# Rebalancing the attention phase: xT high parts and one stack of k rows moved to GpSimd, logits spread over both pairs of a head, context stores regrouped

A Trainium2 kernel in raw Bass, reviewed for correctness before it was run.

## The reference

~~~python
import numpy as np
import jax
import jax.numpy as jnp
def _softmax(x, axis=-1):
    return jax.nn.softmax(x, axis=axis)
def _gelu(x):
    return jax.nn.gelu(x, approximate=True)
def _silu(x):
    return jax.nn.silu(x)
def _sigmoid(x):
    return jax.nn.sigmoid(x)
def _layernorm(x, axis=-1, eps=1e-05):
    m = jnp.mean(x, axis=axis, keepdims=True)
    v = jnp.var(x, axis=axis, keepdims=True)
    return (x - m) / jnp.sqrt(v + eps)
def _scatter_add(tgt, idx, src, axis=0):
    return tgt.at[idx].add(src)
def _segment_sum(src, seg, n):
    return jax.ops.segment_sum(src, seg, n)
kernel_name = 'mk_adj_resnorm_d1_adj_r2_423bc6'
def setup_inputs(seed: int=0):
    np.random.seed(seed)
    _w = jnp.asarray
    def _rec_inputs():
        import jax
        import jax.numpy as jnp
        _gk = jax.random.key(seed)
        x = -0.0001538 + 1 * jax.random.normal(jax.random.fold_in(_gk, 1), (16, 512, 384), jnp.float32)
        _a = jax.random.bernoulli(jax.random.fold_in(_gk, 2), 0.0078125, (16, 512, 512))
        _a = jnp.logical_or(_a, jnp.swapaxes(_a, -1, -2))
        _a = jnp.logical_or(_a, jnp.eye(512, dtype=bool))
        _af = _a.astype(jnp.float32)
        _af = _af * jax.random.uniform(jax.random.fold_in(_gk, 3), (16, 512, 512), jnp.float32, 0.05, 5.06092)
        adj = _af
        return (x, adj)
    x, adj = _rec_inputs()
    def _L0_gnn_setup():
        import jax, jax.numpy as jnp
        import numpy as np
        D_MODEL = 384
        NHEADS = 8
        D_FF = 1536
        B, N = (8, 512)
        EPS = 1e-06
        def _rmsnorm(x, alpha, gamma):
            x = x * jax.lax.rsqrt(jnp.mean(x * x, axis=-1, keepdims=True) + EPS)
            return alpha * x + gamma
        key = jax.random.key(seed)
        ks = jax.random.split(key, 10)
        d, f = (D_MODEL, D_FF)
        s = 1.0 / np.sqrt(d)
        inp = {'x': jax.random.normal(ks[0], (B, N, d), dtype=jnp.float32), 'attn_bias': jax.random.normal(ks[1], (B, N, N), dtype=jnp.float32), 'wq': jax.random.normal(ks[2], (d, d), dtype=jnp.float32) * s, 'bq': jnp.zeros((d,), jnp.float32), 'wk': jax.random.normal(ks[3], (d, d), dtype=jnp.float32) * s, 'bk': jnp.zeros((d,), jnp.float32), 'wv': jax.random.normal(ks[4], (d, d), dtype=jnp.float32) * s, 'bv': jnp.zeros((d,), jnp.float32), 'wo': jax.random.normal(ks[5], (d, d), dtype=jnp.float32) * s, 'bo': jnp.zeros((d,), jnp.float32), 'w1': jax.random.normal(ks[6], (d, f), dtype=jnp.float32) * s, 'b1': jnp.zeros((f,), jnp.float32), 'w2': jax.random.normal(ks[7], (f, d), dtype=jnp.float32) * (1.0 / np.sqrt(f)), 'b2': jnp.zeros((d,), jnp.float32), 'alpha1': jnp.ones((d,), jnp.float32), 'gamma1': jnp.ones((d,), jnp.float32), 'alpha2': jnp.ones((d,), jnp.float32), 'gamma2': jnp.ones((d,), jnp.float32)}
        return inp
    _L0_gnn_all = _L0_gnn_setup()
    _L0_gnn_in = {k: v for k, v in _L0_gnn_all.items() if k in ('wq', 'bq', 'wk', 'bk', 'wv', 'bv', 'wo', 'bo', 'w1', 'b1', 'w2', 'b2', 'alpha1', 'gamma1', 'alpha2', 'gamma2')}
    del _L0_gnn_all
    return {'x': x, 'adj': adj, 'L0_gnn_wq': _L0_gnn_in['wq'], 'L0_gnn_bq': _L0_gnn_in['bq'], 'L0_gnn_wk': _L0_gnn_in['wk'], 'L0_gnn_bk': _L0_gnn_in['bk'], 'L0_gnn_wv': _L0_gnn_in['wv'], 'L0_gnn_bv': _L0_gnn_in['bv'], 'L0_gnn_wo': _L0_gnn_in['wo'], 'L0_gnn_bo': _L0_gnn_in['bo'], 'L0_gnn_w1': _L0_gnn_in['w1'], 'L0_gnn_b1': _L0_gnn_in['b1'], 'L0_gnn_w2': _L0_gnn_in['w2'], 'L0_gnn_b2': _L0_gnn_in['b2'], 'L0_gnn_alpha1': _L0_gnn_in['alpha1'], 'L0_gnn_gamma1': _L0_gnn_in['gamma1'], 'L0_gnn_alpha2': _L0_gnn_in['alpha2'], 'L0_gnn_gamma2': _L0_gnn_in['gamma2']}
def reference(x, adj, L0_gnn_wq, L0_gnn_bq, L0_gnn_wk, L0_gnn_bk, L0_gnn_wv, L0_gnn_bv, L0_gnn_wo, L0_gnn_bo, L0_gnn_w1, L0_gnn_b1, L0_gnn_w2, L0_gnn_b2, L0_gnn_alpha1, L0_gnn_gamma1, L0_gnn_alpha2, L0_gnn_gamma2):
    import jax
    import jax.numpy as jnp
    def _L0_gnn_ref(x, attn_bias, wq, bq, wk, bk, wv, bv, wo, bo, w1, b1, w2, b2, alpha1, gamma1, alpha2, gamma2):
        import jax, jax.numpy as jnp
        import numpy as np
        D_MODEL = 384
        NHEADS = 8
        D_FF = 1536
        B, N = (8, 512)
        EPS = 1e-06
        def _rmsnorm(x, alpha, gamma):
            x = x * jax.lax.rsqrt(jnp.mean(x * x, axis=-1, keepdims=True) + EPS)
            return alpha * x + gamma
        b, n, d = x.shape
        h = NHEADS
        dh = d // h
        scaling = dh ** (-0.5)
        def split_heads(t):
            return t.reshape(b, n, h, dh).transpose(0, 2, 1, 3)
        q = split_heads(x @ wq + bq)
        k = split_heads(x @ wk + bk)
        v = split_heads(x @ wv + bv)
        scores = jnp.einsum('bhqd,bhkd->bhqk', q, k) * scaling
        scores = scores + attn_bias[:, None, :, :]
        attn = jax.nn.softmax(scores, axis=-1)
        ctx = jnp.einsum('bhij,bhjd->bhid', attn, v)
        ctx = ctx.transpose(0, 2, 1, 3).reshape(b, n, d)
        attn_out = ctx @ wo + bo
        x = _rmsnorm(x + attn_out, alpha1, gamma1)
        ff = jax.nn.silu(x @ w1 + b1) @ w2 + b2
        x = _rmsnorm(x + ff, alpha2, gamma2)
        return x
    x = _layernorm(x + _L0_gnn_ref(x, adj, L0_gnn_wq, L0_gnn_bq, L0_gnn_wk, L0_gnn_bk, L0_gnn_wv, L0_gnn_bv, L0_gnn_wo, L0_gnn_bo, L0_gnn_w1, L0_gnn_b1, L0_gnn_w2, L0_gnn_b2, L0_gnn_alpha1, L0_gnn_gamma1, L0_gnn_alpha2, L0_gnn_gamma2), axis=-1)
    return x
_drawn_inputs = setup_inputs
def setup_inputs(seed=0):
    import zlib
    import numpy as np
    out = dict(_drawn_inputs(seed))
    spreads = {'L0_gnn_bq': (0.0, 0.8),
     'L0_gnn_bk': (0.0, 0.8),
     'L0_gnn_bv': (0.0, 0.1),
     'L0_gnn_bo': (0.0, 0.1),
     'L0_gnn_b1': (0.0, 0.34),
     'L0_gnn_b2': (0.0, 0.1),
     'L0_gnn_alpha1': (1.0, 0.2),
     'L0_gnn_gamma1': (1.0, 0.2),
     'L0_gnn_alpha2': (1.0, 0.2),
     'L0_gnn_gamma2': (1.0, 0.2)}
    factors = {}
    for name, (base, spread) in spreads.items():
        noise = np.random.default_rng([zlib.crc32(name.encode()), seed]).standard_normal(out[name].shape)
        drawn = base * np.exp(spread * noise) if base else spread * noise
        out[name] = jnp.asarray(drawn.astype(out[name].dtype))
    for name, factor in factors.items():
        out[name] = (out[name] * factor).astype(out[name].dtype)
    return out
~~~

## The kernel before

This version passed the check below.

Parts that the change does not touch are left out, as marked.

~~~python
from contextlib import ExitStack
import concourse.bass as bass
from concourse import mybir
FP32 = mybir.dt.float32
FP32R = mybir.dt.float32r
ALU = mybir.AluOpType
ACT = mybir.ActivationFunctionType
P = 128
B, N, D = 16, 512, 384
H = 8
DH = D // H
F = 1536
TT = N // P
KT = D // P
JT = F // P
LAST = B - 1
EPS_RMS = 1e-6
EPS_LN = 1e-5
BIG = 3.0e38
DMA = 16
def pieces_of_head(h, first=0, past=DH):
    out, f, end = [], h * DH + first, h * DH + past
    while f < end:
        t = f // P
        n = min(end, (t + 1) * P) - f
        out.append((t, f - t * P, f - h * DH, n))
        f += n
    return out
def heads_of_tile(t):
    return [h for h in range(H) if any(p[0] == t for p in pieces_of_head(h))]
WIDE = 2 * DH + 32
TAIL = 32
TAIL_ROWS = DH - TAIL
GROUP = 32
OWN = 1
COPIED = (0, 2, 3)
HIGH, LOW = 0, 1
STACKS = {"q": [(HIGH, 0, 0, DH), (HIGH, DH, 0, DH), (LOW, 2 * DH, 0, TAIL), (LOW, None, TAIL, DH)],
          "k": [(HIGH, 0, 0, DH), (LOW, DH, 0, DH), (HIGH, 2 * DH, 0, TAIL)]}
assert WIDE == P and OWN * GROUP == TAIL
def stacks_of(kind, t):
    out = []
    for h in heads_of_tile(t):
        for part, row, first, past in STACKS[kind]:
            for tile, src, dim, n in pieces_of_head(h, first, past):
                if tile == t:
                    out.append((h, part, None if row is None else row + dim - first, src, n))
    return out
def tail_heads(t):
    return [h for h in range(H) if pieces_of_head(h, TAIL, DH)[0][0] == t]
LO = 64
V_COLS = LO + DH
ROWS = 16
assert H * ROWS == P and DH == KT * ROWS and LO == DH + ROWS
CTX_PARTS = V_COLS // ROWS
STACK_DMAS = {kind: [len(stacks_of(kind, t)) for t in range(KT)] for kind in "qk"}
PAIRS = 2 * H
AHEAD = 2
SIDE = {1: ["v0", "v1"], 2: ["v2", "v3"], 4: ["k2"], 7: ["q0"], 8: ["k0"], 10: ["q1"], 12: ["k1"], 14: ["q2"]}
XT_AT = {5: (0, 1), 6: (2,)}
PROLOGUE_USES = ["q0", "k0", "q1", "k1", "q2"]
VALUES = ["v0", "v1", "v2", "v3"]
WO_STEPS = ["q0", "k0", "q1", "k1"]
W1_PARTS = 2
W1_ORDER = (0, 3, 1, 2, 4, 5)
W1_AT = {3: 2, 5: 3, 8: 4, 10: 5}
SCALE_AT = {11: (0,), 13: (1,), 14: (2, 3)}
W1_COLS = F // W1_PARTS
PROJECTIONS = [f"{kind}{t}" for t in range(KT) for kind in "qk"]
SHARED_USES = [s for p in range(PAIRS) for s in ([f"pv{(p // 2 - 1) % H}"] if p % 2 else []) + SIDE.get(p, [])]
assert len(SHARED_USES) % 2 == 0
def left_out(step, b):
    if not isinstance(b, int):
        return False
    if b == 0 and step in ("pv7", *VALUES):
        return True
    return b == LAST and step in PROLOGUE_USES
def batch_of(step, b):
    if step == "pv7":
        return b - 1
    return b + 1 if step in PROLOGUE_USES else b
def shared_bank(step, prologue=False):
    return PROLOGUE_USES.index(step) % 2 if prologue else (SHARED_USES.index(step) + 1) % 2
def use_before(step, b):
    at = SHARED_USES.index(step)
# ... lines 86 to 92 left out
def steps_of(p, b, kinds):
    return [(s, s[:-1], int(s[-1])) for s in SIDE.get(p, []) if s[:-1] in kinds and not left_out(s, b)]
def pair_at(b, p):
    return b + p // PAIRS, p % PAIRS // 2, p % 2
def pairs_of(b, p):
    if isinstance(b, int) and not 0 <= b + p // PAIRS < B:
        return []
    return [pair_at(b, p)]
# ... lines 101 to 104 left out
def wait_apart(eng, sem, value, passed):
    if isinstance(value, int):
        wait_past(eng, sem, value)
    else:
        eng.compute_val(value)
        eng.wait_ge(passed, 1)
        eng.wait_ge(sem, value)
class Shared:
    def __init__(self, nc, stack):
        def sb(name, shape, dt=FP32):
            return stack.enter_context(nc.sbuf_tensor(name, shape, dt))
        def sem(name):
            return stack.enter_context(nc.semaphore(name))
# ... lines 118 to 163 left out
        self.x1T_lo_done = sem("x1T_lo_done")
    def store_context(self, sp, ctx_dram, b, h):
        sp.wait_ge(self.ctx_staged, H * b + h + 1)
        sp.dma_start(ctx_dram[b, h * ROWS:(h + 1) * ROWS, :, :].rearrange("r k n -> k r n"),
                     self.ctx_stage[0:V_COLS, h % 2, :]).then_inc(self.ctx_stored[h % 2], DMA)
    def load_x1_rows(self, sp, x, b):
        sp.dma_start(self.x1, x[b].rearrange("(t p) d -> p t d", p=P)).then_inc(self.x1_rows_loaded, DMA)
    def load_context(self, sp, ctx_dram, b):
        sp.dma_start(self.ctx_raw[:, :, :], ctx_dram[b]).then_inc(self.ctx_loaded, DMA)
    def invert_sums(self, dve, b, part):
        dve.wait_ge(self.ctx_loaded, DMA * (b + 1))
# ... lines 175 to 212 left out
    def first_power(self, pool, b, t):
        wait_apart(pool, self.squared1, TT * b + t + 1, self.consts_ready)
        pool.tensor_scalar(self.mean_sq[:, t:t + 1], self.sum_sq[:, t:t + 1], 1.0 / D, EPS_RMS,
                           ALU.mult, ALU.add).then_inc(self.mean1_ready, 1)
# ... lines 217 to 252 left out
def attention_phase(nc, shared, x, xT, adj, wq, bqT, wk, bkT, wv, bvT, wo, bo, w1, b1T, alpha1, gamma1,
                    ctx_dram):
    ctx = ExitStack()
    with ctx:
        def sb(name, shape, dt=FP32):
            return ctx.enter_context(nc.sbuf_tensor(name, shape, dt))
        def pb(name, shape):
            return ctx.enter_context(nc.psum_tensor(name, shape, FP32))
        def sem(name):
            return ctx.enter_context(nc.semaphore(name))
# ... lines 263 to 287 left out
        consts_loaded = sem("consts_loaded")
        xT_loaded = sem("xT_loaded")
        adj_loaded = [sem(f"adj_loaded{i}") for i in range(2)]
        adj_first_loaded = [sem(f"adj_first_loaded{i}") for i in range(2)]
        consts_ready = shared.consts_ready
        w_step = sem("w_step")
        w_ready = {n: sem(f"w{n}_split") for n in "qkv"}
        xT_hi_done = sem("xT_hi_done")
        xT_split = sem("xT_split")
        proj_ready = sem("proj_ready")
        proj_hi = sem("proj_hi")
        proj_lo = sem("proj_lo")
        stacked = {n: [sem(f"{n}_stacked{t}") for t in range(KT)] for n in "qk"}
        tails_copied = sem("tails_copied")
        v_ready = sem("v_ready")
        v_hi_done = sem("v_hi_done")
# ... lines 304 to 321 left out
        def w1_part(i):
            half = 2 * (W1_ORDER.index(i) % 2)
            raw = adj_first[:, half:half + 2, :].rearrange("p t n -> p (t n)")[:, 0:W1_COLS]
            k, cols = i // W1_PARTS, slice(i % W1_PARTS * W1_COLS, (i % W1_PARTS + 1) * W1_COLS)
            return raw, w1[k * P:(k + 1) * P, cols], shared.w1_hi[:, k, cols], shared.w1_lo[:, k, cols]
        x1T_banks = ps_s[0:KT]
        def score_no(b, h, qt):
            return H * TT * b + TT * h + qt + 1
        def ring(h, qt):
            return (TT * h + qt) % 8
        def proj_at(kind, t):
            return PROJECTIONS.index(f"{kind}{t}")
        def proj_no(b, kind, t):
            return 2 * KT * b + proj_at(kind, t) + 1
        def tails_no(b, h):
            return 2 * len(COPIED) * (H * b + h + 1)
        def tail(tile, g):
            return tile[g * GROUP:g * GROUP + TAIL_ROWS]
        def context_at(b, p):
            return pairs_of(b, p - 2) if p % 2 else []
        block = ctx.enter_context(nc.Block())
        @block.sync
        def _(sp):
            def load_xT(b):
                sp.dma_start(xT_raw[:, :, :], xT[b].rearrange("(k p) n -> p k n", p=P)).then_inc(xT_loaded, DMA)
            def load_adj(tile, b, pair, loaded):
                rows = adj[b, 2 * pair * P:2 * (pair + 1) * P, :]
                sp.dma_start(tile, rows.rearrange("(t p) k -> p t k", p=P)).then_inc(loaded, DMA)
            def load_adj_first(b):
                for pair in range(2):
                    load_adj(adj_first[:, 2 * pair:2 * pair + 2, :], b, pair, adj_first_loaded[pair])
            def load_adj_pair(b, pair):
                wait_apart(sp, logits_ready, score_no(b - 1, H - 1, 2 * pair + 1), consts_loaded)
                load_adj(adj_s[:, 2 * pair:2 * pair + 2, :], b, pair, adj_loaded[pair])
            def stack_projection(b, kind, t, earlier):
                if not isinstance(earlier, int) or earlier >= 0:
# ... lines 358 to 360 left out
                for h, part, row, src, n in stacks_of(kind, t):
                    to = tail(tails, OWN)[:, h, :] if row is None else wide_of[kind][row:row + n, h, :]
                    sp.dma_start(to.bitcast(FP32), stage[kind][src:src + n, part, :].bitcast(FP32))\
                        .then_inc(stacked[kind][t], DMA)
# ... lines 365 to 372 left out
            def seam(p):
                if p == 0:
                    sp.wait_ge(xT_split, KT * B)
                    shared.load_x1_rows(sp, x, 0)
                    sp.wait_ge(logits_ready, score_no(LAST, 0, TT - 1))
                    for i in W1_ORDER[0:2]:
                        load_w1(i)
                if p in W1_AT:
                    sp.wait_ge(w1_lo_done, W1_AT[p] - 1)
                    load_w1(W1_ORDER[W1_AT[p]])
                if p == 8:
                    for par in range(2):
                        sp.wait_ge(ctx_stored[par], DMA * H)
                    sp.wait_ge(shared.ctx_split, KT)
                    shared.load_context(sp, ctx_dram, 1)
            def batch(b, last=False):
                for p in range(PAIRS):
                    if p == 0 and not last:
                        sp.wait_ge(xT_split, KT * (b + 1))
                        load_xT(b + 1)
                    if p == 1 and not last:
                        wait_apart(sp, logits_ready, score_no(b, 0, TT - 1), consts_loaded)
                        load_adj_first(b + 1)
                    if last:
                        seam(p)
                    if p == 8 and isinstance(b, int) and b == LAST - 1:
                        load_ahead()
                    if p == 3 and isinstance(b, int) and b == LAST - 1:
                        for par in range(2):
                            sp.wait_ge(ctx_stored[par], DMA * H // 2)
                        sp.wait_ge(wo_split, 1)
                        shared.load_context(sp, ctx_dram, 0)
                    if p == 13 and not last:
                        load_adj_pair(b + 1, 0)
                        load_adj_pair(b + 1, 1)
                    for step, kind, t in steps_of(p - 1, b, "qk"):
                        of = batch_of(step, b)
                        stack_projection(of, kind, t, of - 1)
                    for of, h, _ in context_at(b, p):
                        shared.store_context(sp, ctx_dram, of, h)
            wide = probs[:, :, :].rearrange("p a n -> p (a n)")
            for i, (n, w) in enumerate((("q", wq), ("k", wk), ("v", wv))):
                sp.dma_start(wide[:, i * KT * D:(i + 1) * KT * D].rearrange("p (k n) -> p k n", k=KT),
                             w.rearrange("(k p) n -> p k n", p=P)).then_inc(w_loaded[n], DMA)
                if n == "q":
                    load_xT(0)
                    sp.dma_start(bq_c[:, :], bqT).then_inc(consts_loaded, DMA)
                    sp.dma_start(bk_c[:, :], bkT).then_inc(consts_loaded, DMA)
            load_adj_first(0)
            load_adj(adj_s[:, 2:4, :], 0, 1, adj_loaded[1])
            load_adj(adj_s[:, 0:2, :], 0, 0, adj_loaded[0])
            sp.dma_start(wo_raw, wo.rearrange("(k p) d -> p k d", p=P)).then_inc(wo_loaded, DMA)
            for step in PROLOGUE_USES:
                stack_projection(0, step[0], int(step[1]), -1)
            batch(0)
            with sp.Fori(1, LAST - 1) as b:
                batch(b)
            batch(LAST - 1)
            batch(LAST, last=True)
        @block.gpsimd
        def _(pool):
            def xT_low(b, k):
                wait_apart(pool, xT_hi_done, KT * b + k + 1, consts_ready)
                pool.tensor_tensor(xT_lo[:, k, :], xT_raw[:, k, :], xT_hi[:, k, :].bitcast(FP32),
                                   ALU.subtract).then_inc(xT_split, 1)
            def copy_tails(b, h):
                t = pieces_of_head(h, TAIL, DH)[0][0]
                for kind in "qk":
                    wait_apart(pool, stacked[kind][t], DMA * STACK_DMAS[kind][t] * (b + 1), consts_ready)
                n = tails_no(b, h) - 2 * len(COPIED)
                for g in COPIED:
                    wait_past(pool, tails_copied, n)
                    pool.nop(nofuse=True)
                    pool.tensor_copy(tail(tails, g)[:, h, :], wide_of["k"][TAIL:DH, h, :]).then_inc(tails_copied, 1)
                    pool.wait_ge(tails_copied, n + 1)
                    pool.nop(nofuse=True)
                    pool.tensor_copy(tail(q_tails, g)[:, h, :], tail(tails, OWN)[:, h, g * P:(g + 1) * P])\
                        .then_inc(tails_copied, 1)
                    n += 2
            def behind_tails(b, h):
                pool.wait_ge(tails_copied, tails_no(b, h))
            def split_w1(i):
                raw, _, hi, lo = w1_part(i)
                pool.wait_ge(w1_loaded[i], DMA)
                pool.tensor_copy(hi, raw).then_inc(w1_hi_done, 1)
                pool.wait_ge(w1_hi_done, W1_ORDER.index(i) + 1)
                pool.tensor_tensor(lo, raw, hi.bitcast(FP32), ALU.subtract).then_inc(w1_lo_done, 1)
            def batch(b):
                behind_tails(b, H - 1 - len(tail_heads(KT - 1)))
                for ks in XT_AT.values():
                    for k in ks:
                        xT_low(b + 1, k)
                pool.wait_ge(xT_split, KT * (b + 2))
                for h in tail_heads(KT - 1):
                    copy_tails(b, h)
                for t in range(KT - 1):
                    for h in tail_heads(t):
                        copy_tails(b + 1, h)
            def last_batch():
                pool.wait_ge(proj_ready, proj_no(LAST, "q", 2))
                split_w1(0)
                pool.wait_ge(shared.consts_loaded, 5 * DMA)
                shared.add_bo(pool, 0)
                pool.wait_ge(v_ready, TT * B)
                split_w1(3)
                pool.wait_ge(w1_lo_done, 2)
                copy_tails(LAST, H - 3)
                behind_tails(LAST, H - 3)
                pool.wait_ge(proj_ready, proj_no(LAST, "k", 2))
                split_w1(1)
                pool.wait_ge(w1_lo_done, 3)
# ... lines 484 to 496 left out
                for t in range(1, TT):
                    shared.add_gamma(pool, 0, t)
            pool.memset(v_s[:, :, :, DH:LO].bitcast(FP32), 1.0).then_inc(consts_ready, 1)
            pool.memset(shared.minus_half[:, :], -0.5).then_inc(consts_ready, 1)
            pool.memset(ident[:, :], 0.0).then_inc(consts_ready, 1)
            pool.wait_ge(consts_ready, 3)
            pool.affine_select(out=ident[:, :], in_=ident[:, :], compare_op=ALU.not_equal, fill=1.0,
                               base=0, pattern=[[-1, P]], channel_multiplier=1).then_inc(consts_ready, 1)
            for k in range(KT):
                xT_low(0, k)
            pool.wait_ge(wo_loaded, DMA)
            pool.tensor_copy(shared.wo_hi[:, :, :], wo_raw).then_inc(wo_hi_done, 1)
# ... lines 509 to 518 left out
            batch(LAST - 1)
            behind_tails(LAST, H - 1 - len(tail_heads(KT - 1)))
            shared.divide_context(pool, 0)
            last_batch()
        @block.scalar
        def _(act):
            def project_hi(b, kind, t, bank):
                act.wait_ge(proj_ready, proj_no(b, kind, t))
                if t > 0:
                    act.wait_ge(stacked[kind][t - 1], DMA * STACK_DMAS[kind][t - 1] * (b + 1))
                else:
                    wait_past(act, stacked[kind][KT - 1], DMA * STACK_DMAS[kind][KT - 1] * b)
                bias = bq_c if kind == "q" else bk_c
                nc.scalar.activation(stage[kind][:, 0, :], ps_g[bank][:, :], ACT.Identity,
                                     bias=bias[:, t:t + 1]).then_inc(proj_hi, 1)
            def xT_high(b, k):
                act.wait_ge(xT_loaded, DMA * (b + 1))
                wait_past(act, proj_ready, 2 * KT * b)
                nc.scalar.activation(xT_hi[:, k, :], xT_raw[:, k, :], ACT.Copy).then_inc(xT_hi_done, 1)
            def v_hi(b, kt):
                act.wait_ge(v_ready, TT * b + kt + 1)
                wait_past(act, pv_ready, H * b)
                nc.scalar.activation(v_s[:, kt, :, 0:DH],
                                     ps_g[shared_bank(f"v{kt}")][:, 0:D].rearrange("p (h d) -> p h d", h=H),
                                     ACT.Copy)\
                  .then_inc(v_hi_done, 1)
            def exponent(b, h, qt):
                at = ring(h, qt)
                wait_apart(act, logits_ready, score_no(b, h, qt), consts_ready)
                nc.scalar.activation(probs[:, at, :], probs[:, at, :], ACT.Exp, scale=-1.0,
                                     bias=neg_max[:, at:at + 1]).then_inc(exp_done, 1)
# ... lines 550 to 561 left out
            def context(k):
                if k == 0:
                    act.wait_ge(shared.consts_loaded, 5 * DMA)
                    act.wait_ge(proj_ready, 2 * KT * B)
                shared.context_high(act, xT_hi, 0, k)
            def first_square(p):
                for step in SIDE.get(p - 1, []):
                    if step in WO_STEPS:
                        shared.first_square(act, 0, WO_STEPS.index(step))
# ... lines 571 to 573 left out
            def batch(b, last=False):
                for p in range(PAIRS):
                    h, pair = p // 2, p % 2
                    pT_high(b, h, 2 * pair)
                    pT_high(b, h, 2 * pair + 1)
                    if pair == 0:
                        values_high(b, p)
                    if last:
                        first_square(p)
                    for of, ahead, half in pairs_of(b, p + AHEAD):
                        exponent(of, ahead, 2 * half)
                        exponent(of, ahead, 2 * half + 1)
                    for of, done, _ in context_at(b, p):
                        stage_context(of, done)
                    if pair == 1:
                        values_high(b, p)
                    for step, kind, t in steps_of(p, b, ("q", "k")):
                        project_hi(batch_of(step, b), kind, t, shared_bank(step))
                    for k in XT_AT.get(p, ()):
                        if last:
                            context(k)
                        else:
                            xT_high(b + 1, k)
            for k in range(KT):
                xT_high(0, k)
            act.wait_ge(consts_loaded, 2 * DMA)
            act.wait_ge(consts_ready, 4)
            act.wait_ge(bq_scaled, 1)
            def prologue_hi(step):
                project_hi(0, step[0], int(step[1]), shared_bank(step, prologue=True))
            for step in PROLOGUE_USES[:2]:
                prologue_hi(step)
            for kt in range(TT):
                v_hi(0, kt)
            for step in PROLOGUE_USES[2:-1]:
                prologue_hi(step)
            for qt in range(TT):
                exponent(0, 0, qt)
            prologue_hi(PROLOGUE_USES[-1])
            batch(0)
            with act.Fori(1, LAST) as b:
                batch(b)
            batch(LAST, last=True)
            act.wait_ge(shared.wo_ready, TT)
            for k in range(KT):
                shared.x1T_high(act, x1T_banks[k], 0, k)
            stage_context(LAST, H - 1)
        @block.vector
        def _(dve):
            def project_lo(b, kind, t, bank):
                dve.wait_ge(proj_hi, proj_no(b, kind, t))
                bias = bq_c if kind == "q" else bk_c
                nc.vector.scalar_tensor_tensor(out=stage[kind][:, 1, :], in0=ps_g[bank][:, :],
                                               scalar=bias[:, t:t + 1], in1=stage[kind][:, 0, :].bitcast(FP32),
                                               op0=ALU.add, op1=ALU.subtract).then_inc(proj_lo, 1)
            def v_lo(b, kt):
                dve.wait_ge(v_hi_done, TT * b + kt + 1)
                nc.vector.tensor_tensor(v_s[:, kt, :, LO:V_COLS],
                                        ps_g[shared_bank(f"v{kt}")][:, 0:D].rearrange("p (h d) -> p h d", h=H),
                                        v_s[:, kt, :, 0:DH].bitcast(FP32), ALU.subtract).then_inc(v_lo_done, 1)
            def logits(b, h):
                for qt in range(TT):
                    at, pair = ring(h, qt), qt // 2
                    rows = adj_first[:, qt, :] if h == 0 else adj_s[:, qt, :]
                    wait_apart(dve, scores_ready, score_no(b, h, qt), consts_loaded)
                    if h == 0:
                        wait_apart(dve, adj_first_loaded[pair], DMA * (b + 1), consts_loaded)
                    elif h == 1:
                        wait_apart(dve, adj_loaded[pair], DMA * (b + 1), consts_loaded)
                    wait_apart(dve, transposed, score_no(b, h, qt) - 2 * TT, consts_loaded)
                    nc.vector.tensor_tensor_reduce(out=probs[:, at, :], in0=ps_s[qt][:, :],
                                                   in1=rows, scale=-1.0, scalar=BIG,
                                                   op0=ALU.add, op1=ALU.min,
                                                   accum_out=neg_max[:, at:at + 1]).then_inc(logits_ready, 1)
            def pT_low(b, h, qt):
                dve.wait_ge(pT_hi_done, score_no(b, h, qt))
                nc.vector.tensor_tensor(pT_lo[:, h % 2, qt, :, :].rearrange("p k i -> p (k i)"), ps_t[qt % 2][:, :],
                                        pT_hi[:, h % 2, qt, :, :].rearrange("p k i -> p (k i)").bitcast(FP32),
                                        ALU.subtract).then_inc(pT_lo_done, 1)
            def first_norm(p):
                for step in SIDE.get(p - 1, []):
                    if step in WO_STEPS:
                        t = WO_STEPS.index(step)
                        if t == 0:
                            dve.wait_ge(shared.consts_loaded, 5 * DMA)
                        shared.first_residual(dve, ps_g[shared_bank(step)], 0, t)
                for t in SCALE_AT.get(p, ()):
                    shared.first_scale(dve, 0, t)
            def seam(p):
                if p == 6:
                    dve.wait_ge(shared.consts_loaded, 5 * DMA)
                for k in XT_AT.get(p - 1, ()):
                    shared.context_low(dve, xT_hi, xT_lo, 0, k)
                if p in (10, 12, 15):
                    shared.invert_sums(dve, 1, (10, 12, 15).index(p))
            def batch(b, last=False):
                for p in range(PAIRS):
                    h, pair = p // 2, p % 2
                    pT_low(b, h, 2 * pair)
                    pT_low(b, h, 2 * pair + 1)
                    for step, kind, t in steps_of(p - 1, b, "qk"):
                        project_lo(batch_of(step, b), kind, t, shared_bank(step))
                    if last:
                        first_norm(p)
                        seam(p)
                    for _, _, kt in steps_of(p, b, "v"):
                        v_lo(b, kt)
                    if pair == 0:
                        for of, ahead, _ in pairs_of(b, p + AHEAD):
                            logits(of, ahead)
                    if p in (6, 8, 10, 12) and isinstance(b, int) and b == LAST - 1:
                        shared.invert_sums(dve, 0, (p - 6) // 2)
            wide = probs[:, :, :].rearrange("p a n -> p (a n)")
            steps = 0
            for i, n in enumerate("qkv"):
                w_raw = wide[:, i * KT * D:(i + 1) * KT * D]
                dve.wait_ge(w_loaded[n], DMA)
                if n == "q":
                    nc.vector.tensor_scalar(w_raw, w_raw, DH ** -0.5, None, ALU.mult).then_inc(w_step, 1)
                    steps += 1
                    dve.wait_ge(w_step, steps)
                hi, lo = (w[n][:, :, :].rearrange("p k n -> p (k n)") for w in (w_hi, w_lo))
                nc.vector.tensor_copy(hi, w_raw).then_inc(w_step, 1)
                steps += 1
                dve.wait_ge(w_step, steps)
                nc.vector.tensor_tensor(lo, w_raw, hi.bitcast(FP32), ALU.subtract).then_inc(w_ready[n], 1)
                if n == "k":
                    dve.wait_ge(consts_loaded, 2 * DMA)
                    nc.vector.tensor_scalar(bq_c[:, :], bq_c[:, :], DH ** -0.5, None, ALU.mult)\
                        .then_inc(bq_scaled, 1)
            dve.wait_ge(bq_scaled, 1)
            dve.wait_ge(w_ready["v"], 1)
            def prologue_lo(step):
                project_lo(0, step[0], int(step[1]), shared_bank(step, prologue=True))
            for step in PROLOGUE_USES[:2]:
                prologue_lo(step)
            for kt in range(TT):
                v_lo(0, kt)
            for step in PROLOGUE_USES[2:-1]:
                prologue_lo(step)
            logits(0, 0)
            prologue_lo(PROLOGUE_USES[-1])
            batch(0)
            with dve.Fori(1, LAST - 1) as b:
                batch(b)
            batch(LAST - 1)
            batch(LAST, last=True)
            for k in range(KT):
                shared.x1T_low(dve, x1T_banks[k], 0, k)
        @block.tensor
        def _(pe):
            def wait_for_bank(step, b):
                user, of = use_before(step, b)
                kind, no = user[:-1], int(user[-1])
                if kind == "v":
                    pe.wait_ge(v_lo_done, TT * of + no + 1)
                elif kind == "pv":
                    pe.wait_ge(ctx_staged, H * of + no + 1)
                elif isinstance(of, int) and of == B:
                    pe.wait_ge(shared.resid1_ready, WO_STEPS.index(user) + 1)
                else:
                    pe.wait_ge(proj_lo, proj_no(of, kind, no))
            def three_passes(out, pairs, done, split=None):
                n = 0
                for i, ((a_hi, a_lo), (b_hi, b_lo)) in enumerate(pairs):
                    if split is not None:
                        pe.wait_ge(split, i + 1)
                    for lhsT, rhs in ((a_hi, b_hi), (a_hi, b_lo), (a_lo, b_hi)):
                        last = nc.tensor.matmul(out, lhsT=lhsT, rhs=rhs, start=(n == 0),
                                                stop=(n == 3 * len(pairs) - 1))
                        n += 1
                last.then_inc(done, 1)
# ... lines 746 to 756 left out
            def scores(b, h):
                for t, *_ in pieces_of_head(h):
                    pe.wait_ge(stacked["q"][t], DMA * STACK_DMAS["q"][t] * (b + 1))
                    pe.wait_ge(stacked["k"][t], DMA * STACK_DMAS["k"][t] * (b + 1))
                pe.wait_ge(tails_copied, tails_no(b, h))
                for qt in range(TT):
                    wait_past(pe, logits_ready, score_no(b, h, qt) - TT)
# ... lines 764 to 766 left out
                for qt in range(TT):
# ... lines 768 to 771 left out
                    nc.tensor.matmul(ps_s[qt][:, :], lhsT=q_tail, rhs=k_tail,
                                     start=False, stop=True).then_inc(scores_ready, 1)
            def transpose_probs(b, h, qt):
                pe.wait_ge(exp_done, score_no(b, h, qt))
# ... lines 776 to 804 left out
            def batch(b, last=False):
                for p in range(PAIRS):
# ... lines 807 to 818 left out
                    for step, kind, t in steps_of(p, b, ("q", "k")):
                        wait_for_bank(step, b)
                        of = batch_of(step, b)
                        if t == 0 and kind == "q":
                            pe.wait_ge(xT_split, KT * (of + 1))
                        project(kind, t, shared_bank(step))
                    if last:
# ... lines 826 to 835 left out
            prologue_project(1)
            pe.wait_ge(consts_ready, 4)
            pe.wait_ge(w_ready["v"], 1)
            for kt in range(TT):
# ... lines 840 to 856 left out
def feed_forward_phase(nc, shared, x, ctx_dram, w2, b2, alpha2, gamma2, out):
    ctx = ExitStack()
    with ctx:
        def sb(name, shape, dt=FP32):
            return ctx.enter_context(nc.sbuf_tensor(name, shape, dt))
        def pb(name, shape):
            return ctx.enter_context(nc.psum_tensor(name, shape, FP32))
        def sem(name):
            return ctx.enter_context(nc.semaphore(name))
        BUFS = 3
# ... lines 867 to 922 left out
        JC = JT // 3
        CHUNKS = []
# ... lines 925 to 927 left out
        CHUNK_AT = {2: 0, 7: 1, 10: 2}
        CTX_AT = {4: 0, 5: 1, 6: 2}
        WO_AT = {8: 0, 9: 1, 10: 2, 11: 3}
        block = ctx.enter_context(nc.Block())
        @block.sync
        def _(sp):
# ... lines 934 to 940 left out
            def store(b, t):
                sp.wait_ge(out_ready, TT * b + t + 1)
                sp.dma_start(out[b, t * P:(t + 1) * P, :], z[:, t, :]).then_inc(out_stored, DMA)
            def batch(b, first=False, two_more=True, last=False):
                if two_more and not first:
                    wait_apart(sp, ctx_split, KT * (b + 2), consts_loaded)
# ... lines 947 to 979 left out
        def _(pool):
            def second_power(b, t):
                wait_apart(pool, squared2, TT * b + t + 1, consts_ready)
                pool.tensor_scalar(mean_sq[:, t:t + 1], sum_sq[:, t:t + 1], 1.0 / D, EPS_RMS,
                                   ALU.mult, ALU.add).then_inc(mean2_ready, 1)
# ... lines 985 to 987 left out
            def inverse_std(b, t):
                wait_apart(pool, aggregated, TT * b + t + 1, consts_ready)
                pool.tensor_scalar(var_eps[:, t:t + 1], mean_var[:, t, 1:2], EPS_LN, None, ALU.add)\
                    .then_inc(var_ready, 1)
# ... lines 992 to 994 left out
            def first_norm(b):
# ... lines 996 to 999 left out
                shared.add_gamma(pool, b, TT - 1)
            def batch(b, first=False, two_more=True, last=False):
                if not first:
                    inverse_std(b - 1, TT - 1)
# ... lines 1004 to 1031 left out
        def _(act):
# ... lines 1033 to 1040 left out
            def x1T_high(b, k):
                wait_past(act, up_ready, JT * b)
                shared.x1T_high(act, ps_x[k], b, k)
            def batch(b, first=False, two_more=True, last=False):
                for j in range(JT):
                    act.wait_ge(up_ready, JT * b + j + 1)
# ... lines 1047 to 1075 left out
        def _(dve):
# ... lines 1077 to 1099 left out
            def finish(b, t):
                dve.wait_ge(inv_std_ready, TT * b + t + 1)
                nc.vector.tensor_scalar(z[:, t, :], z[:, t, :], mean_var[:, t, 0:1], inv_std[:, t:t + 1],
                                        ALU.subtract, ALU.mult).then_inc(out_ready, 1)
            def batch(b, first=False, two_more=True, last=False):
                for j in range(JT):
                    dve.wait_ge(h_hi_done, JT * b + j + 1)
# ... lines 1107 to 1153 left out
        def _(pe):
# ... lines 1155 to 1162 left out
            def project_out(b, t):
# ... lines 1164 to 1167 left out
                shared.project_out(ps_x[t % 2], ctx_hi, ctx_lo, t)
            def batch(b, first=False, two_more=True, last=False):
                pe.wait_ge(x1T_lo_done, KT * (b + 1))
                for j in range(JT):
# ... lines 1172 to 1180 left out
                if first:
                    pe.wait_ge(chunk_lo, len(CHUNKS))
                for t in range(TT):
                    wait_past(pe, resid2_ready, TT * b + t + 1 - 2)
# ... lines 1185 to 1202 left out
def transformer_layer(nc, x, xT, adj, wq, bqT, wk, bkT, wv, bvT, wo, bo, w1, b1T, w2, b2,
                      alpha1, gamma1, alpha2, gamma2, out):
    ctx_dram = nc.dram_tensor("ctx_dram", (B, P, CTX_PARTS, N), FP32, kind="Internal").ap()
# ... lines 1206 to 1209 left out
def kernel(x, adj, **layer):
# ... lines 1211 to 1214 left out
    x = _np.asarray(x)
    def per_partition(v, tiles):
        return v.reshape(tiles, -1).T
    def by_rows(v):
# ... lines 1219 to 1229 left out
    for name, a in ins:
        arrays[f"in_{name}"] = _np.ascontiguousarray(a)
        args.append(nc.dram_tensor(f"in_{name}", a.shape, mybir.dt.from_np(a.dtype), kind="ExternalInput").ap())
    args.append(nc.dram_tensor("out_0", (B, N, D), FP32, kind="ExternalOutput").ap())
# ... lines 1234 to 1237 left out
~~~

## The change

The change takes work off ScalarE and the DMA queue in the attention loop. GpSimd now makes both halves of the xT split for later batches, and it copies the first 32 rows of each k head into rows 96 to 127 in place of a stacking DMA. On VectorE the four logits tiles of a head are spread over its two pairs where no q or k projection needs the slot, so that exponents and transposes are fed more evenly. Context stores are issued at the head of the next pair.

~~~diff
--- before.py
+++ after.py
@@ -33,11 +33,12 @@
 TAIL_ROWS = DH - TAIL
 GROUP = 32
 OWN = 1
 COPIED = (0, 2, 3)
+COPIES = 2 * len(COPIED) + 1
 HIGH, LOW = 0, 1
 STACKS = {"q": [(HIGH, 0, 0, DH), (HIGH, DH, 0, DH), (LOW, 2 * DH, 0, TAIL), (LOW, None, TAIL, DH)],
-          "k": [(HIGH, 0, 0, DH), (LOW, DH, 0, DH), (HIGH, 2 * DH, 0, TAIL)]}
+          "k": [(HIGH, 0, 0, DH), (LOW, DH, 0, DH)]}
 assert WIDE == P and OWN * GROUP == TAIL
 def stacks_of(kind, t):
     out = []
     for h in heads_of_tile(t):
@@ -56,15 +57,18 @@
 STACK_DMAS = {kind: [len(stacks_of(kind, t)) for t in range(KT)] for kind in "qk"}
 PAIRS = 2 * H
 AHEAD = 2
 SIDE = {1: ["v0", "v1"], 2: ["v2", "v3"], 4: ["k2"], 7: ["q0"], 8: ["k0"], 10: ["q1"], 12: ["k1"], 14: ["q2"]}
-XT_AT = {5: (0, 1), 6: (2,)}
+CONTEXT_AT = {5: (0, 1), 6: (2,)}
 PROLOGUE_USES = ["q0", "k0", "q1", "k1", "q2"]
 VALUES = ["v0", "v1", "v2", "v3"]
 WO_STEPS = ["q0", "k0", "q1", "k1"]
 W1_PARTS = 2
 W1_ORDER = (0, 3, 1, 2, 4, 5)
 W1_AT = {3: 2, 5: 3, 8: 4, 10: 5}
+LOGITS_AT = []
+for p in range(0, PAIRS, 2):
+    LOGITS_AT += [range(TT), ()] if any(s[0] in "qk" for s in SIDE.get(p, [])) else [range(0, 2), range(2, TT)]
 SCALE_AT = {11: (0,), 13: (1,), 14: (2, 3)}
 W1_COLS = F // W1_PARTS
 PROJECTIONS = [f"{kind}{t}" for t in range(KT) for kind in "qk"]
 SHARED_USES = [s for p in range(PAIRS) for s in ([f"pv{(p // 2 - 1) % H}"] if p % 2 else []) + SIDE.get(p, [])]
@@ -333,9 +337,9 @@
             return PROJECTIONS.index(f"{kind}{t}")
         def proj_no(b, kind, t):
             return 2 * KT * b + proj_at(kind, t) + 1
         def tails_no(b, h):
-            return 2 * len(COPIED) * (H * b + h + 1)
+            return COPIES * (H * b + h + 1)
         def tail(tile, g):
             return tile[g * GROUP:g * GROUP + TAIL_ROWS]
         def context_at(b, p):
             return pairs_of(b, p - 2) if p % 2 else []
@@ -386,8 +390,10 @@
                     sp.wait_ge(shared.ctx_split, KT)
                     shared.load_context(sp, ctx_dram, 1)
             def batch(b, last=False):
                 for p in range(PAIRS):
+                    for of, h, _ in context_at(b, p - 1):
+                        shared.store_context(sp, ctx_dram, of, h)
                     if p == 0 and not last:
                         sp.wait_ge(xT_split, KT * (b + 1))
                         load_xT(b + 1)
                     if p == 1 and not last:
@@ -407,10 +413,8 @@
                         load_adj_pair(b + 1, 1)
                     for step, kind, t in steps_of(p - 1, b, "qk"):
                         of = batch_of(step, b)
                         stack_projection(of, kind, t, of - 1)
-                    for of, h, _ in context_at(b, p):
-                        shared.store_context(sp, ctx_dram, of, h)
             wide = probs[:, :, :].rearrange("p a n -> p (a n)")
             for i, (n, w) in enumerate((("q", wq), ("k", wk), ("v", wv))):
                 sp.dma_start(wide[:, i * KT * D:(i + 1) * KT * D].rearrange("p (k n) -> p k n", k=KT),
                              w.rearrange("(k p) n -> p k n", p=P)).then_inc(w_loaded[n], DMA)
@@ -428,21 +432,32 @@
             with sp.Fori(1, LAST - 1) as b:
                 batch(b)
             batch(LAST - 1)
             batch(LAST, last=True)
+            for of, h, _ in context_at(LAST, PAIRS - 1):
+                shared.store_context(sp, ctx_dram, of, h)
         @block.gpsimd
         def _(pool):
             def xT_low(b, k):
                 wait_apart(pool, xT_hi_done, KT * b + k + 1, consts_ready)
                 pool.tensor_tensor(xT_lo[:, k, :], xT_raw[:, k, :], xT_hi[:, k, :].bitcast(FP32),
                                    ALU.subtract).then_inc(xT_split, 1)
+            def xT_split_both(b, k):
+                wait_apart(pool, xT_loaded, DMA * (b + 1), consts_ready)
+                wait_past(pool, proj_ready, 2 * KT * b)
+                pool.nop(nofuse=True)
+                pool.tensor_copy(xT_hi[:, k, :], xT_raw[:, k, :]).then_inc(xT_hi_done, 1)
+                xT_low(b, k)
             def copy_tails(b, h):
                 t = pieces_of_head(h, TAIL, DH)[0][0]
                 for kind in "qk":
                     wait_apart(pool, stacked[kind][t], DMA * STACK_DMAS[kind][t] * (b + 1), consts_ready)
-                n = tails_no(b, h) - 2 * len(COPIED)
+                n = tails_no(b, h) - COPIES + 1
+                wait_past(pool, tails_copied, n - 1)
+                pool.nop(nofuse=True)
+                pool.tensor_copy(wide_of["k"][2 * DH:WIDE, h, :], wide_of["k"][0:TAIL, h, :]).then_inc(tails_copied, 1)
                 for g in COPIED:
-                    wait_past(pool, tails_copied, n)
+                    pool.wait_ge(tails_copied, n)
                     pool.nop(nofuse=True)
                     pool.tensor_copy(tail(tails, g)[:, h, :], wide_of["k"][TAIL:DH, h, :]).then_inc(tails_copied, 1)
                     pool.wait_ge(tails_copied, n + 1)
                     pool.nop(nofuse=True)
@@ -458,11 +473,10 @@
                 pool.wait_ge(w1_hi_done, W1_ORDER.index(i) + 1)
                 pool.tensor_tensor(lo, raw, hi.bitcast(FP32), ALU.subtract).then_inc(w1_lo_done, 1)
             def batch(b):
                 behind_tails(b, H - 1 - len(tail_heads(KT - 1)))
-                for ks in XT_AT.values():
-                    for k in ks:
-                        xT_low(b + 1, k)
+                for k in range(KT):
+                    xT_split_both(b + 1, k)
                 pool.wait_ge(xT_split, KT * (b + 2))
                 for h in tail_heads(KT - 1):
                     copy_tails(b, h)
                 for t in range(KT - 1):
@@ -588,13 +602,11 @@
                     if pair == 1:
                         values_high(b, p)
                     for step, kind, t in steps_of(p, b, ("q", "k")):
                         project_hi(batch_of(step, b), kind, t, shared_bank(step))
-                    for k in XT_AT.get(p, ()):
-                        if last:
+                    if last:
+                        for k in CONTEXT_AT.get(p, ()):
                             context(k)
-                        else:
-                            xT_high(b + 1, k)
             for k in range(KT):
                 xT_high(0, k)
             act.wait_ge(consts_loaded, 2 * DMA)
             act.wait_ge(consts_ready, 4)
@@ -630,10 +642,10 @@
                 dve.wait_ge(v_hi_done, TT * b + kt + 1)
                 nc.vector.tensor_tensor(v_s[:, kt, :, LO:V_COLS],
                                         ps_g[shared_bank(f"v{kt}")][:, 0:D].rearrange("p (h d) -> p h d", h=H),
                                         v_s[:, kt, :, 0:DH].bitcast(FP32), ALU.subtract).then_inc(v_lo_done, 1)
-            def logits(b, h):
-                for qt in range(TT):
+            def logits(b, h, tiles=range(TT)):
+                for qt in tiles:
                     at, pair = ring(h, qt), qt // 2
                     rows = adj_first[:, qt, :] if h == 0 else adj_s[:, qt, :]
                     wait_apart(dve, scores_ready, score_no(b, h, qt), consts_loaded)
                     if h == 0:
@@ -661,9 +673,9 @@
                     shared.first_scale(dve, 0, t)
             def seam(p):
                 if p == 6:
                     dve.wait_ge(shared.consts_loaded, 5 * DMA)
-                for k in XT_AT.get(p - 1, ()):
+                for k in CONTEXT_AT.get(p - 1, ()):
                     shared.context_low(dve, xT_hi, xT_lo, 0, k)
                 if p in (10, 12, 15):
                     shared.invert_sums(dve, 1, (10, 12, 15).index(p))
             def batch(b, last=False):
@@ -677,11 +689,10 @@
                         first_norm(p)
                         seam(p)
                     for _, _, kt in steps_of(p, b, "v"):
                         v_lo(b, kt)
-                    if pair == 0:
-                        for of, ahead, _ in pairs_of(b, p + AHEAD):
-                            logits(of, ahead)
+                    for of, ahead, _ in pairs_of(b, p + AHEAD):
+                        logits(of, ahead, LOGITS_AT[p])
                     if p in (6, 8, 10, 12) and isinstance(b, int) and b == LAST - 1:
                         shared.invert_sums(dve, 0, (p - 6) // 2)
             wide = probs[:, :, :].rearrange("p a n -> p (a n)")
             steps = 0
~~~

## The check

The check is the build for the chip, then a run in the instruction-level simulator with its race detector on. The run must end, and the outputs must be finite and agree with the reference within bounds. The ways it can end:

A. it passes
B. a data race: two accesses to the same memory (SBUF, PSUM or DRAM) that nothing orders, a PSUM bank conflict among them
C. a semaphore race: a wait that different increments can meet, or an increment or clear that is not ordered with a wait and can change what the wait sees
D. deadlock or hang: instructions wait on each other for ever, whether the build finds the cycle, the simulator stops, or the run times out
E. NaN or inf turns up in an output or on the way
F. wrong values: finite, but they differ from the reference by more than the check allows
G. a read of memory that was never written or still holds another tile's data, or an access out of bounds
H. the build refuses the kernel: no space, an operand or instruction that the hardware rules do not allow, or a check of the builder such as low-precision accumulation
I. the chip stops the program with an error

## The review, before the run

**tails_copied.** `COPIES` is 2·3+1 = 7 and `tails_no` is 7·(8b+h+1). `copy_tails` waits for 7·(8b+h), makes one copy, then three groups of two. That is seven increments with consecutive thresholds. PE and `behind_tails` both go through `tails_no`. Safe.

**wide_of["k"] rows 96:128.** The source rows 0:32 come by stacking DMA.
- Head 2 has dims 0–31 in tile 0 and its tail in tile 1. Head 5 has dims 0–15 in tile 1. Pool has already waited for those earlier tiles of the same batch while serving earlier heads.
- `STACK_DMAS` is derived from `STACKS`, so its counts shrink with the removed entry.
- PE reads after `pe.wait_ge(tails_copied, tails_no(b, h))`.
- A copy across quadrants on Pool already existed for the tails.

Safe.

**xT_hi on Pool.** `xT_split_both` waits for `xT_loaded` and for `proj_ready` ≥ 2·KT·b, the same conditions that ACT's `xT_high` uses. k2 at p=4 follows v3 at p=2 on PE, so the value projections are finished too. `load_xT` still waits for `xT_split`. `xT_hi_done` gets three ACT increments first, which Pool waits for in the prologue, and only Pool increments afterwards. Safe.

**Context stores.** `context_at(b, p - 1)` at the start of p takes the same program position as the end of p-1. At p=0 it gives head 6 of b-1, and nothing for batch 0. The last head 6 is stored after `batch(LAST)`. Safe.

**Logits split.** `LOGITS_AT` gives qt 0,1 on the even pair and 2,3 on the odd pair for p = 0/1, 2/3 and 6/7. For p = 4, 8, 10, 12 and 14 all four stay on the even pair. The heads match: `pairs_of(b, 2)` and `pairs_of(b, 3)` both name head 1. What needs care is where the logits now stand relative to other work in the odd pair, above all p=1, where `SIDE[1]` is v0, v1. The condition looks only at q and k steps of the even p.

ACT at p=1 runs in this order:
1. `pT_high` twice.
2. `exponent(b, 1, 2)` and `exponent(b, 1, 3)`.
3. `stage_context`.
4. `if pair == 1: values_high(b, p)`, which issues v_hi for v0 and v1.

DVE at p=1 runs in this order:
1. `pT_low` twice.
2. `v_lo(b, 0)` and `v_lo(b, 1)`.
3. `logits(b, 1, range(2, 4))`.

Batch 0 escapes because `left_out` drops `VALUES` and the prologue did them. In batch 1:
- ACT's `exponent(1, 1, 2)` waits for `logits_ready` ≥ `score_no(1,1,2)` = 32+4+2+1 = 39.
- DVE has done 32 for batch 0, 4 for head 0 and 2 for head 1, which is 38. The 39th is in the `logits` call behind `v_lo`.
- `v_lo(1, 0)` waits for `v_hi_done` ≥ 5. The prologue left it at 4.
- The fifth increment is ACT's `v_hi(1, 0)`, which ACT issues only after both exponents.

ACT waits for DVE and DVE waits for ACT. Both queues are in order and no other engine increments either semaphore. Before the change all four logits were issued at p=0, so the exponents of p=1 found them ready.

The body of `values_high` is not shown. Its arguments and the matching `steps_of(p, b, "v")` on DVE imply that it runs the v steps of p. If it lagged by one pair, v2 and v3 at p=2/3 would close the same kind of loop.

At p=2, `values_high` precedes the exponents, so that pair is fine. At p=7 the projection's low half comes on DVE at p=8, so that pair is fine too.

**Numerics and layout.** The same values take another route, and Pool already splits w1 with the same copy and subtract. Nothing in batch 0 looks unordered.

The place that deserves the least trust is p=1 of batch 1: `v_lo` before `logits` on DVE against exponents before `values_high` on ACT.

A 3%, B 2%, C 1%, D 91%, E 0.5%, F 1%, G 0.5%, H 1%, I 0%.

Forecast: D

## The result

The version deadlocked.

~~~text
DeadlockException: Deadlock detected!
simulate(): machine quiescent with 25 timeline(s) still parked — deadlock:
  core 0 I-1973: parked on SemWait { wait: SyncWait { sync_type: semaphore, id: 152, ant_name: Some("logits_ready"), wait_mode: sem_ge_reg, wait_value: None, wait_reg: Some("Activation_tmp_1969") }, receive_overhead_ns: 8 }
  core 0 I-1975: parked on DeviceAcquire { device: Engine { engine: Activation, component: WAIT_STAGE }, role: OTHER, parts: DeviceParts { mask: 65535, mode: 0 } }
  core 0 I-2837: parked on SemWait { wait: SyncWait { sync_type: semaphore, id: 149, ant_name: Some("v_hi_done"), wait_mode: sem_ge_reg, wait_value: None, wait_reg: Some("DVE_tmp_2834") }, receive_overhead_ns: 7 }
  core 0 I-2839: parked on DeviceAcquire { device: Engine { engine: DVE, component: WAIT_STAGE }, role: OTHER, parts: DeviceParts { mask: 65535, mode: 0 } }
  core 0 I-4237: parked on DeviceAcquire { device: Engine { engine: PE, component: WAIT_STAGE }, role: OTHER, parts: DeviceParts { mask: 65535, mode: 0 } }
  core 0 I-4237: parked on SemWait { wait: SyncWait { sync_type: semaphore, id: 102, ant_name: Some("ctx_staged"), wait_mode: sem_ge_reg, wait_value: None, wait_reg: Some("PE_tmp_4234") }, receive_overhead_ns: 29 }
  core 0 I-4238: parked on DeviceAcquire { device: Engine { engine: PE, component: WAIT_STAGE }, role: OTHER, parts: DeviceParts { mask: 65535, mode: 0 } }
  core 0 I-4239: parked on DeviceAcquire { device: Engine { engine: PE, component: WAIT_STAGE }, role: OTHER, parts: DeviceParts { mask: 65535, mode: 0 } }
  core 0 I-4240: parked on DeviceAcquire { device: Engine { engine: PE, component: WAIT_STAGE }, role: OTHER, parts: DeviceParts { mask: 65535, mode: 0 } }
  core 0 I-4241: parked on DeviceAcquire { device: Engine { engine: PE, component: WAIT_STAGE }, role: OTHER, parts: DeviceParts { mask: 65535, mode: 0 } }
  core 0 I-4242: parked on DeviceAcquire { device: Engine { engine: PE, component: WAIT_STAGE }, role: OTHER, parts: DeviceParts { mask: 65535, mode: 0 } }
  core 0 I-4243: parked on DeviceAcquire { device: Engine { engine: PE, component: WAIT_STAGE }, role: OTHER, parts: DeviceParts { mask: 65535, mode: 0 } }
  core 0 I-4244: parked on DeviceAcquire { device: Engine { engine: PE, component: WAIT_STAGE }, role: OTHER, parts: DeviceParts { mask: 65535, mode: 0 } }
  core 0 I-8189: parked on SemWait { wait: SyncWait { sync_type: semaphore, id: 102, ant_name: Some("ctx_staged"), wait_mode: sem_ge_reg, wait_value: None, wait_reg: Some("SP_tmp_264") }, receive_overhead_ns: 0 }
[cut]
~~~

## The repair

A later version passed the same check. Against the failing version:

~~~diff
--- before.py
+++ after.py
@@ -672,32 +672,37 @@
                 for t in SCALE_AT.get(p, ()):
                     shared.first_scale(dve, 0, t)
             def seam(p):
                 if p == 6:
                     dve.wait_ge(shared.consts_loaded, 5 * DMA)
                 for k in CONTEXT_AT.get(p - 1, ()):
                     shared.context_low(dve, xT_hi, xT_lo, 0, k)
                 if p in (10, 12, 15):
                     shared.invert_sums(dve, 1, (10, 12, 15).index(p))
+            def values_low(b, p):
+                for _, _, kt in steps_of(p, b, "v"):
+                    v_lo(b, kt)
             def batch(b, last=False):
                 for p in range(PAIRS):
                     h, pair = p // 2, p % 2
                     pT_low(b, h, 2 * pair)
                     pT_low(b, h, 2 * pair + 1)
                     for step, kind, t in steps_of(p - 1, b, "qk"):
                         project_lo(batch_of(step, b), kind, t, shared_bank(step))
                     if last:
                         first_norm(p)
                         seam(p)
-                    for _, _, kt in steps_of(p, b, "v"):
-                        v_lo(b, kt)
+                    if pair == 0:
+                        values_low(b, p)
                     for of, ahead, _ in pairs_of(b, p + AHEAD):
                         logits(of, ahead, LOGITS_AT[p])
+                    if pair == 1:
+                        values_low(b, p)
                     if p in (6, 8, 10, 12) and isinstance(b, int) and b == LAST - 1:
                         shared.invert_sums(dve, 0, (p - 6) // 2)
             wide = probs[:, :, :].rearrange("p a n -> p (a n)")
             steps = 0
             for i, n in enumerate("qkv"):
                 w_raw = wide[:, i * KT * D:(i + 1) * KT * D]
                 dve.wait_ge(w_loaded[n], DMA)
                 if n == "q":
                     nc.vector.tensor_scalar(w_raw, w_raw, DH ** -0.5, None, ALU.mult).then_inc(w_step, 1)
~~~

## Which parts matter

Each of these was run through the same check:

- only the part of the repair at lines 681 to 681 (from `def batch(b, last=False):`) of the failing version: deadlocked, as before

## Why

**The fault.** The change calls `logits` on every pair, with `logits(of, ahead, LOGITS_AT[p])`. For p = 0 and 1 no q or k step stands in `SIDE.get(0, [])`, so tiles 0 and 1 of the head go to p = 0 and tiles 2 and 3 to p = 1. `SIDE[1]` holds v0 and v1. VectorE now has two jobs in that pair, and it does them in the opposite order to ScalarE.

On ScalarE, p = 1 runs in this code order:
1. two `pT_high`
2. `exponent(of, ahead, 2 * half)` and the one after it
3. `stage_context(of, done)`
4. `values_high(b, p)`, under `if pair == 1`

On VectorE, p = 1 runs in this order:
1. two `pT_low`
2. `v_lo(b, kt)` for v0 and v1
3. `logits` for tiles 2 and 3

**The counts.** Batch 0 leaves out `VALUES`, so it gets through. In batch 1 the exponent of head 1, tile 2 waits for `logits_ready` ≥ 32+4+2+1 = 39. VectorE has issued 32 for batch 0, 4 for head 0 of batch 1 and 2 for head 1, which is 38. The 39th stands behind `v_lo(1, 0)`, which waits for `v_hi_done` ≥ 5. The prologue left that semaphore at 4. The fifth increment comes from `values_high`, which ScalarE issues after the exponents. Each engine therefore waits for an instruction that the other has queued behind its own wait.

These are the two waits in the message: Activation on `logits_ready` and DVE on `v_hi_done`. Both are in the `sem_ge_reg` form, as loop code gives. The waits on `ctx_staged` by PE and SP fit as consequences. `stage_context` for head 7 of batch 0 stands behind the stuck exponents, v1 wants the bank that pv7 used, and `store_context` at the head of p = 2 wants the same head.

**The old order.** All four logits were issued at p = 0, ahead of `v_lo` at p = 1. The counts up to 40, which the exponents of p = 1 wait for, did not stand behind any `v_lo` of batch 1.

**The repair.** On odd pairs `values_low(b, p)` moves behind `logits`, under `if pair == 1`. VectorE then runs logits before values, as ScalarE runs exponents before values, and the cycle is gone from the program order. This is a cure and silences nothing. The `if pair == 0` branch takes odd pairs out of the early place and leaves p = 2 as it was; there ScalarE also does values before exponents. Only p = 1 and p = 2 have v steps, so p = 1 is the only pair whose order changes.

The new function `values_low` by itself does nothing. That is the part run alone at line 681, and it deadlocked as before. The repaired version keeps the GpSimd split of xT, the GpSimd copy of the k rows, the regrouped stores and the split of the logits, so the first three are not the fault, and the split closes the cycle through its place behind `v_lo` at p = 1.

**Not settled.** The message prints no register values, so the trip and the thresholds come from the counting above. The body of `values_high` and PE's order within a pair are among the lines left out, and the tool text is cut. Keeping four logits at p = 0 would also break this cycle by the same reasoning; not run. Moving `values_high` ahead of the exponents on odd pairs would put it ahead of `stage_context` as well, and v1 waits for the bank that `stage_context` empties, so by the same reasoning that would close another cycle; not run.

## On a chip

It would hang on a chip too: the Trainium skill ("PSUM — Partial Sum Buffer") says the ScalarE and VectorE queues are strict FIFO, so neither increment can overtake the wait in front of it. The Trainium skill ("Debugging Trainium Hangs") lists unsatisfiable semaphore waits as a cause of kernel hangs. No chip run is shown.

## The review in hindsight

The review forecast D and named the ScalarE and VectorE waits that the tool printed. The deciding step was writing out both engines' order for p = 1 and then counting 38 against 39 for `logits_ready` and 4 against 5 for `v_hi_done`. It also saw why batch 0 does not show the fault: `left_out` drops `VALUES` there.

It noticed too that the condition in `LOGITS_AT` looks only at q and k steps of the even p, which is why the pair holding v0 and v1 was given logits. It did not follow the stall on to PE and SP through `ctx_staged`, but the forecast did not need that. No real flaw.

## What to carry to other kernels

When work is moved to a later slot on one in-order engine, list everything in that slot on each engine that exchanges semaphores with it. If A feeds B through one semaphore and B feeds A through another, check that they do not each wait for the other's signal ahead of giving their own, and follow the waits through any third engine, such as the one that needs a bank freed. Count the values at the first trip in which every step is present: here batch 0 left the value steps out, and by the count the cycle first closed in batch 1.
